# A change to a kernel

A Trainium2 kernel in raw Bass. Each change is traced through the code before it is run; then its result is given, and at the end why.

## The inputs

From the reference program:

~~~python
kernel_name = 'mk_dlrm_tower_d1_rec_r8_8c864c'
~~~

The reference program's inputs, by name, type and shape:

~~~text
dense_ctx: float32 [2048, 16]
ids: int32 [2048, 27]
tbl_0: float32 [12500, 128]
tbl_1: float32 [1000, 128]
tbl_2: float32 [1250, 128]
tbl_3: float32 [1000, 128]
tbl_4: float32 [1000, 128]
tbl_5: float32 [12500, 128]
tbl_6: float32 [1000, 128]
tbl_7: float32 [12500, 128]
tbl_8: float32 [125000, 128]
tbl_9: float32 [1000, 128]
tbl_10: float32 [1250, 128]
tbl_11: float32 [12500, 128]
tbl_12: float32 [1250, 128]
tbl_13: float32 [1250, 128]
tbl_14: float32 [12500, 128]
tbl_15: float32 [1000, 128]
tbl_16: float32 [1250, 128]
tbl_17: float32 [1250, 128]
tbl_18: float32 [1250, 128]
tbl_19: float32 [1000, 128]
tbl_20: float32 [1000, 128]
tbl_21: float32 [1000, 128]
tbl_22: float32 [12500, 128]
tbl_23: float32 [12500, 128]
tbl_24: float32 [1250, 128]
tbl_25: float32 [12500, 128]
tbl_26: float32 [1250, 128]
W_top1: float32 [367, 512]
b_top1: float32 [512]
W_top2: float32 [512, 256]
b_top2: float32 [256]
W_top3: float32 [256, 1]
~~~

## The kernel

This version passes the check below. Lines that stand in the diff are not repeated here, as marked.

~~~python
from contextlib import ExitStack
import concourse.bass as bass
from concourse import mybir
F32 = mybir.dt.float32
F16 = mybir.dt.float16
BF16 = mybir.dt.bfloat16
I32 = mybir.dt.int32
ALU = mybir.AluOpType
ACT = mybir.ActivationFunctionType
P = 128
BATCH = 2048
FEATS = 27
DIM = 128
DENSE = 16
HID1, HID2 = 512, 256
# ... lines 16 to 22 stand in the diff
OH_ROWS = 1000
CHUNKS = 8
OH_P = OH_ROWS // CHUNKS
PARTS = 3
GATHERED = [f for f in range(FEATS) if f not in OH_FEATS]
NG = len(GATHERED)
FPB = 4
BANKS = [GATHERED[k:k + FPB] for k in range(0, NG, FPB)]
NB = len(BANKS)
SPM, MPU = 4, 4
QUAD = 32
RUN = COLS // SPM
UNITS = P // SPM // MPU
# ... lines 36 to 53 stand in the diff
        if out and f == out[-1][1] + out[-1][2]:
            out[-1][2] += 1
# ... lines 56 to 63 stand in the diff
    return NB * j + (NB * t + k) // 2
def turns_of(j, t, half):
# ... lines 66 to 81 stand in the diff
    eng.wait_ge(sem, value)
def dlrm(nc, inp, z_dram, y_dram):
    with ExitStack() as ctx:
        def sb(name, shape, dt=F32):
            return ctx.enter_context(nc.sbuf_tensor(name, shape, dt))
        def bank(name):
            return ctx.enter_context(nc.psum_tensor(name, [P, 512], F32))
        def sem(name):
            return ctx.enter_context(nc.semaphore(name))
        ids = sb("ids", [P, TILES, FEATS], I32)
        ids_all = sb("ids_all", [P, PAIRS, TILES * FEATS], I32)
        ids16 = sb("ids16", [P, PAIRS, TILES * FEATS], F16)
        rows = [sb(f"rows{t}", [P, NG, DIM]) for t in range(TILES)]
        embT = sb("embT", [P, TILES, P, QUAD])
        raw = [sb(f"raw{i}", [P, CHUNKS, DIM]) for i in range(4)]
        table = [sb(f"table{x}", [P, CHUNKS, PARTS, DIM], BF16) for x in range(len(OH_FEATS))]
        row_ids = sb("row_ids", [P, CHUNKS], I32)
        row_idsf = sb("row_idsf", [P, CHUNKS])
        spread = [sb(f"spread{i}", [P, 2, COLS], F16) for i in range(STEPS)]
# ... lines 101 to 106 stand in the diff
        ident = sb("ident", [P, P])
        ident16 = sb("ident16", [P, P], F16)
        dense = sb("dense", [P, TILES, DENSE])
        w1 = sb("w1", [P, len(KROWS), HID1])
        w2 = sb("w2", [P, M1, HID2])
        w3 = sb("w3", [P, M2])
        b1 = sb("b1", [P, M1])
        b2 = sb("b2", [P, M2])
        ps_turn = [bank(f"ps_turn{i}") for i in range(2)]
        ps_dot = [bank(f"ps_dot{i}") for i in range(2)]
        ps_mlp = [bank(f"ps_mlp{i}") for i in range(2)]
        ps_spread = bank("ps_spread")
        ps_pick = bank("ps_pick")
        ids_loaded = [sem(f"ids_loaded{t}") for t in range(TILES)]
        ids_all_loaded = sem("ids_all_loaded")
        ids16_ready = sem("ids16_ready")
        rows_free = sem("rows_free")
        gathered = [[sem(f"gathered{t}_{k}") for k in range(NB)] for t in range(TILES)]
        turned = [sem(f"turned{i}") for i in range(2)]
        turn_taken = [sem(f"turn_taken{i}") for i in range(2)]
        raw_loaded = [sem(f"raw_loaded{i}") for i in range(4)]
        part_ready = [sem(f"part_ready{i}") for i in range(len(OH_FEATS))]
        rest_ready = [sem(f"rest_ready{i}") for i in range(len(OH_FEATS))]
        spread_done = sem("spread_done")
        spread_taken = sem("spread_taken")
        onehot_ready = sem("onehot_ready")
        picked = sem("picked")
        pick_taken = sem("pick_taken")
        dotted = [sem(f"dotted{i}") for i in range(2)]
# ... lines 136 to 141 stand in the diff
        l2_done = sem("l2_done")
        l3_done = sem("l3_done")
        mlp_taken = [sem(f"mlp_taken{i}") for i in range(2)]
        y_stored = sem("y_stored")
        ident_zero = sem("ident_zero")
        ident_ready = sem("ident_ready")
        ident16_ready = sem("ident16_ready")
        row_ids_made = sem("row_ids_made")
        row_ids_ready = sem("row_ids_ready")
        w1_zero = sem("w1_zero")
        tails_zero = sem("tails_zero")
        w1_loaded = sem("w1_loaded")
        w2_loaded = sem("w2_loaded")
        w3_loaded = sem("w3_loaded")
# ... lines 156 to 161 stand in the diff
            nc.gpsimd.memset(ident[:, :], 0.0).then_inc(ident_zero, 1)
            pool.wait_ge(ident_zero, 1)
            nc.gpsimd.affine_select(out=ident[:, :], in_=ident[:, :], compare_op=ALU.not_equal, fill=1.0,
# ... lines 165 to 170 stand in the diff
                    for k, feats in enumerate(BANKS):
                        if not isinstance(j, int):
                            pool.wait_ge(turned[turn_half(t, k)], turns_before(j - 1, t, k) + 1)
                            pool.sem_inc(rows_free, 1)
                        for f in feats:
                            nc.gpsimd.indirect_dma_start(
                                rows[t][:, GATHERED.index(f), :], None, inp[f"tbl_{f}"],
                                bass.IndirectOffsetOnAxis(ap=ids[:, t, f:f + 1], axis=0),
                            ).then_inc(gathered[t][k], 16)
            gather_pair(0)
            with pool.Fori(1, PAIRS) as j:
                gather_pair(j)
        @block.sync
        def _(sp):
            def load_ids(j, t):
                sp.dma_start(ids[:, t, :], ids_v[j, :, t, :]).then_inc(ids_loaded[t], 16)
            def load_dense(j):
                wait_if(sp, dense_turned, j)
                sp.dma_start(dense[:, :, :], dense_v[j]).then_inc(dense_loaded, 16)
            def refill_ids(j):
                for t in range(TILES):
                    sp.wait_ge(turned[turn_half(t, NB - 1)], turns_before(j, t, NB - 1) + 1)
                    load_ids(j + 1, t)
# ... lines 194 to 207 stand in the diff
            for x, f in enumerate(OH_FEATS):
                if x >= 4:
                    sp.wait_ge(part_ready[x - 4], PARTS)
                sp.dma_start(raw[x % 4][0:OH_P, :, :],
# ... lines 212 to 221 stand in the diff
            for m in range(M2):
                sp.dma_start(b2[:, m:m + 1], inp["b_top2"][m * P:(m + 1) * P].rearrange("(p o) -> p o", o=1)).then_inc(bias_loaded, 16)
                sp.dma_start(w3[:, m:m + 1], inp["W_top3"][m * P:(m + 1) * P, :]).then_inc(w3_loaded, 16)
            refill_ids(0)
            bounce(0)
            with sp.Fori(1, PAIRS - 1) as j:
                refill_ids(j)
# ... lines 229 to 236 stand in the diff
            half = turn_half(t, k)
            eng.wait_ge(turned[half], turns_before(j, t, k) + 1)
            for at, f, n in runs(BANKS[k]):
                last = copy(embT[:, t, :, f:f + n].rearrange("d p f -> d f p"),
                            ps_turn[half][:, at * P:(at + n) * P].rearrange("d (f p) -> d f p", f=n))
            last.then_inc(turn_taken[half], 1)
# ... lines 243 to 255 stand in the diff
            def take_spread(j, step):
                act.wait_ge(spread_done, STEPS * j + step + 1)
                n = len(ONEHOT[step])
                nc.scalar.copy(spread[step][:, 0:n, :],
                               ps_spread[:, 0:n * COLS].rearrange("p (x c) -> p x c", x=n)).then_inc(spread_taken, 1)
            def take_picked(j, step):
                act.wait_ge(picked, STEPS * j + step + 1)
                feats = ONEHOT[step]
                n = len(feats)
                by = feats[-1] - feats[0] if n > 1 else 1
                for t in range(TILES):
                    last = nc.scalar.copy(
# ... lines 268 to 301 stand in the diff
                if mlp:
                    layer1(j - 1, 3)
                dots_unit(j, 1, 2)
                if mlp:
                    layer2(j - 1, 0)
                dots_unit(j, 1, 4)
                if mlp:
                    layer2(j - 1, 1)
                dots_unit(j, 1, 6)
# ... lines 311 to 349 stand in the diff
            nc.vector.tensor_copy(row_idsf[:, :], row_ids[:, :]).then_inc(row_ids_ready, 1)
            dve.wait_ge(ids_all_loaded, 16)
            nc.vector.tensor_copy(ids16[:, :, :], ids_all[:, :, :]).then_inc(ids16_ready, 1)
            dve.wait_ge(row_ids_ready, 1)
            def make_onehot(j, step):
                dve.wait_ge(spread_taken, STEPS * j + step + 1)
                for i in range(len(ONEHOT[step])):
                    for c in range(CHUNKS):
# ... lines 358 to 387 stand in the diff
                    make_onehot(j + 1, 0)
# ... lines 389 to 413 stand in the diff
                wait_if(pe, spread_taken, STEPS * j + step)
                for i, f in enumerate(ONEHOT[step]):
                    for t in range(TILES):
                        at = (i * TILES + t) * P
                        one = ids16[:, bass.ds(j, 1), t * FEATS + f].to_broadcast([P, P])
                        last = nc.tensor.matmul(ps_spread[:, at:at + P], one, ident16[:, :], start=True, stop=True)
                last.then_inc(spread_done, 1)
            def pick(j, x):
                step, i = divmod(x, 2)
                if i == 0:
                    wait_if(pe, pick_taken, STEPS * j + step)
                pe.wait_ge(onehot_ready, len(OH_FEATS) * j + x + 1)
                if isinstance(j, int):
                    pe.wait_ge(part_ready[x], PARTS)
                for c in range(CHUNKS):
                    for part in range(PARTS):
                        last = nc.tensor.matmul(ps_pick[:, i * COLS:(i + 1) * COLS], table[x][0:OH_P, c, part, :],
                                                onehot[x][0:OH_P, c, :], start=(c == 0 and part == 0),
                                                stop=(c == CHUNKS - 1 and part == PARTS - 1))
                if x == TABLES[step][-1]:
                    last.then_inc(picked, 1)
            def turn(j, t, k):
                half = turn_half(t, k)
                pe.wait_ge(gathered[t][k], 16 * len(BANKS[k]) * (j + 1))
                wait_if(pe, turn_taken[half], turns_before(j, t, k))
                for i, f in enumerate(BANKS[k]):
                    last = nc.tensor.transpose(ps_turn[half][:, i * P:(i + 1) * P],
                                               rows[t][:, GATHERED.index(f), :], ident[:, :])
                last.then_inc(turned[half], 1)
            def dot(j, t, u):
                if u == 0:
                    for half in range(2):
                        pe.wait_ge(turn_taken[half], turns_of(j, t, half))
                    pe.wait_ge(pick_taken, STEPS * (j + 1))
                wait_if(pe, dot_taken[u % 2], dots_until(j, t) + u // 2)
                for m in range(MPU):
                    q = u * MPU + m
                    left = embT[:, t, q * SPM:(q + 1) * SPM, :].rearrange("d s f -> d (s f)")[:, 0:M_DOT]
# ... lines 452 to 494 stand in the diff
                dot(j, 1, 1)
                if mlp:
                    layer1(j - 1, 3)
                dot(j, 1, 2)
                dot(j, 1, 3)
                if mlp:
                    layer2(j - 1, 0)
                dot(j, 1, 4)
                dot(j, 1, 5)
                if mlp:
                    layer2(j - 1, 1)
                dot(j, 1, 6)
                dot(j, 1, 7)
                if ahead:
                    spread_ids(j + 1, 0)
                if mlp:
                    layer3(j - 1)
            def pair(j, ahead):
                spread_ids(j, 1)
# ... lines 514 to 543 stand in the diff
            pe.wait_ge(w3_loaded, 16 * M2)
# ... lines 545 to 556 stand in the diff
    import concourse.bacc as _bacc
    from concourse import mybir as _mybir
    from concourse.bass_utils import run_bass_kernel_spmd as _run
    nc = _bacc.Bacc("TRN2", target_bir_lowering=False, num_devices=1)
    arrays, aps = {}, {}
    for name in _INS:
# ... lines 563 to 569 stand in the diff
    return r.results[0]["out_0_dram"]
~~~

## The check

Each version is built for the chip and then run in the instruction-level simulator with its race detector on. The run must end, and the outputs must be finite and agree with the reference within bounds. A version can fail by a data race, a semaphore race, a deadlock, NaN or inf, wrong values, a read of memory that it has not written, or a refusal by the build. The simulator fills memory that was never written with NaN and refuses most reads of bytes that still belong to an earlier tile.

## Change 1, to the kernel above

~~~diff
--- before.py
+++ after.py
@@ -16,7 +16,7 @@
 TILES = 2
 COLS = TILES * P
 PAIRS = BATCH // COLS
-ONEHOT = [[3, 4], [9, 15], [19, 20]]
+ONEHOT = [[3, 4], [9, 15], [20]]
 STEPS = len(ONEHOT)
 TABLES = [range(2 * i, 2 * i + len(step)) for i, step in enumerate(ONEHOT)]
 OH_FEATS = [f for step in ONEHOT for f in step]
@@ -36,18 +36,19 @@
 I_ROWS = 28
 M_DOT = (SPM - 1) * QUAD + I_ROWS
 PJ = FEATS - 1
-STARS = [(17, 10, 28), (9, 8, 16), (1, 8, 8)]
-BASES = [0, 280, 408]
-ZROWS = 472
-ZLAST = ZROWS - 3 * P
-DENSE_AT = 96
-KROWS = [P, P, P, DENSE_AT + DENSE]
-NZDMA = SPM * len(STARS)
+BLOCKS = [[26, 24, 14], [22, 20, 16, 6], [18, 12, 10, 8, 4, 2]]
+FIRST = [0, 0, DENSE]
+DENSE_CHUNK = len(FIRST) - 1
+KROWS = [first + sum(2 * r for r in chunk) for first, chunk in zip(FIRST, BLOCKS)]
+Z_PLACES = [(r, c, FIRST[c] + sum(2 * x for x in chunk[:n]))
+            for c, chunk in enumerate(BLOCKS) for n, r in enumerate(chunk)]
+assert max(KROWS) <= P and sorted(r for r, _, _ in Z_PLACES) == list(range(2, FEATS, 2))
 M1, M2 = HID1 // P, HID2 // P
 USE_L1 = list(range(1, 1 + M1))
 USE_L2 = list(range(1 + M1, 1 + M1 + M2))
 USE_L3 = 1 + M1 + M2
 MLP_USES = USE_L3 + 1
+W1_LOADS = 2 * len(Z_PLACES) + 1
 def runs(feats):
     out = []
     for i, f in enumerate(feats):
@@ -56,8 +57,8 @@
         else:
             out.append([i, f, 1])
     return out
-def mlp_before(j, use):
-    return MLP_USES // 2 * j + use // 2
+def mlp_before(n, use):
+    return MLP_USES // 2 * n + use // 2
 def turn_half(t, k):
     return (NB * t + k) % 2
 def turns_before(j, t, k):
@@ -66,16 +67,6 @@
     return NB * j + (NB * (t + 1) - 1 - half) // 2 + 1
 def dots_until(j, t):
     return TILES * (UNITS // 2) * j + UNITS // 2 * t
-def w1_pieces():
-    for (j0, n, r), base in zip(STARS, BASES):
-        for j in range(j0, j0 + n):
-            row, left, src = base + (j - j0) * r, j, j * (j - 1) // 2
-            while left:
-                m = min(left, P - row % P)
-                yield row, src, m
-                row, left, src = row + m, left - m, src + m
-    yield 3 * P + DENSE_AT, FEATS * PJ // 2, DENSE
-W1_LOADS = len(list(w1_pieces()))
 def wait_if(eng, sem, value):
     if isinstance(value, int) and value <= 0:
         return
@@ -101,6 +92,7 @@
         onehot = [sb(f"onehot{x}", [P, CHUNKS, COLS], BF16) for x in range(len(OH_FEATS))]
         dots = sb("dots", [P, PJ, RUN])
         zT = sb("zT", [P, len(KROWS), COLS])
+        z_lastT = sb("z_lastT", [P, len(KROWS), COLS])
         h1T = sb("h1T", [P, M1, COLS])
         h2T = sb("h2T", [P, M2, COLS])
         y = sb("y", [1, BATCH])
@@ -136,6 +128,7 @@
         dot_taken = [sem(f"dot_taken{i}") for i in range(2)]
         z_stored = sem("z_stored")
         z_loaded = sem("z_loaded")
+        z_last_loaded = [sem(f"z_last_loaded{t}") for t in range(TILES)]
         dense_loaded = sem("dense_loaded")
         dense_turned = sem("dense_turned")
         l1_done = sem("l1_done")
@@ -156,6 +149,8 @@
         bias_loaded = sem("bias_loaded")
         ids_v = inp["ids"].rearrange("(j p t) f -> j p t f", p=P, t=TILES)
         dense_v = inp["dense_ctx"].rearrange("(j p t) k -> j p t k", p=P, t=TILES)
+        def columns(tile):
+            return slice(0, COLS) if tile is None else slice(tile * P, (tile + 1) * P)
         block = ctx.enter_context(nc.Block())
         @block.gpsimd
         def _(pool):
@@ -165,6 +160,7 @@
                                     base=0, pattern=[[-1, P]], channel_multiplier=1).then_inc(ident_ready, 1)
             nc.gpsimd.iota(row_ids[:, :], pattern=[[1, CHUNKS]], base=0,
                            channel_multiplier=CHUNKS).then_inc(row_ids_made, 1)
+            nc.gpsimd.memset(w1[:, :, :], 0.0).then_inc(w1_zero, 1)
             def gather_pair(j):
                 for t in range(TILES):
                     pool.wait_ge(ids_loaded[t], 16 * (j + 1))
@@ -194,14 +190,24 @@
             def bounce(j):
                 for i in range(2):
                     sp.wait_ge(dot_taken[i], dots_until(j, TILES))
+                z = z_dram[j].rearrange("(j i c) -> i j c", i=I_ROWS, c=COLS)
                 for s in range(SPM):
-                    for (j0, n, r), base in zip(STARS, BASES):
-                        dst = z_dram[j, base:base + n * r, s * RUN:(s + 1) * RUN]
-                        sp.dma_start(dst.rearrange("(j i) c -> i j c", i=r),
-                                     dots[s * QUAD:s * QUAD + r, j0 - 1:j0 - 1 + n, :]).then_inc(z_stored, 16)
-                sp.wait_ge(z_stored, 16 * NZDMA * (j + 1))
-                sp.dma_start(zT[:, 0:3, :], z_dram[j, 0:3 * P, :].rearrange("(c p) b -> p c b", p=P)).then_inc(z_loaded, 16)
-                sp.dma_start(zT[0:ZLAST, 3, :], z_dram[j, 3 * P:ZROWS, :]).then_inc(z_loaded, 16)
+                    sp.dma_start(z[:, :, s * RUN:(s + 1) * RUN],
+                                 dots[s * QUAD:s * QUAD + I_ROWS, :, :]).then_inc(z_stored, 16)
+                sp.wait_ge(z_stored, 16 * SPM * (j + 1))
+                for r, c, at in Z_PLACES:
+                    sp.dma_start(zT[at:at + 2 * r, c, :], z[0:r, r - 2:r, :]).then_inc(z_loaded, 16)
+            def bounce_tile(t):
+                for i in range(2):
+                    sp.wait_ge(dot_taken[i], dots_until(PAIRS - 1, t + 1))
+                z = z_dram[PAIRS - 1 + t][0:PJ * I_ROWS * P].rearrange("(j i c) -> i j c", i=I_ROWS, c=P)
+                for s in range(SPM):
+                    sp.dma_start(z[:, :, s * QUAD:(s + 1) * QUAD],
+                                 dots[s * QUAD:s * QUAD + I_ROWS, :, t * QUAD:(t + 1) * QUAD]).then_inc(z_stored, 16)
+                sp.wait_ge(z_stored, 16 * SPM * (PAIRS + t))
+                for r, c, at in Z_PLACES:
+                    sp.dma_start(z_lastT[at:at + 2 * r, c, columns(t)],
+                                 z[0:r, r - 2:r, :]).then_inc(z_last_loaded[t], 16)
             for t in range(TILES):
                 load_ids(0, t)
             sp.dma_start(ids_all[:, :, :], inp["ids"].rearrange("(j p t) f -> p j (t f)", p=P, t=TILES)).then_inc(ids_all_loaded, 16)
@@ -212,10 +218,13 @@
                              inp[f"tbl_{f}"].rearrange("(p c) d -> p c d", c=CHUNKS)).then_inc(raw_loaded[x % 4], 16)
                 if x == 3:
                     load_dense(0)
-                    sp.wait_ge(w1_zero, 1)
-                    for row, src, n in w1_pieces():
-                        sp.dma_start(w1[row % P:row % P + n, row // P, :],
-                                     inp["W_top1"][src:src + n, :]).then_inc(w1_loaded, 16)
+            sp.wait_ge(w1_zero, 1)
+            for r, c, at in Z_PLACES:
+                for j in (r - 1, r):
+                    first = at + j - (r - 1)
+                    sp.dma_start(w1[first:first + 2 * j - 1:2, c, :],
+                                 inp["W_top1"][j * (j - 1) // 2:j * (j - 1) // 2 + j, :]).then_inc(w1_loaded, 16)
+            sp.dma_start(w1[0:DENSE, DENSE_CHUNK, :], inp["W_top1"][FEATS * PJ // 2:, :]).then_inc(w1_loaded, 16)
             sp.dma_start(w2[:, :, :], inp["W_top2"].rearrange("(k p) n -> p k n", p=P)).then_inc(w2_loaded, 16)
             for m in range(M1):
                 sp.dma_start(b1[:, m:m + 1], inp["b_top1"][m * P:(m + 1) * P].rearrange("(p o) -> p o", o=1)).then_inc(bias_loaded, 16)
@@ -229,8 +238,9 @@
                 load_dense(j)
                 bounce(j)
             load_dense(PAIRS - 1)
-            bounce(PAIRS - 1)
-            sp.wait_ge(mlp_taken[USE_L3 % 2], mlp_before(PAIRS - 1, USE_L3) + 1)
+            for t in range(TILES):
+                bounce_tile(t)
+            sp.wait_ge(mlp_taken[USE_L3 % 2], mlp_before(PAIRS, USE_L3) + 1)
             sp.dma_start(y_dram, y[:, :]).then_inc(y_stored, 16)
             sp.wait_ge(y_stored, 16)
         def take_turned(eng, copy, j, t, k):
@@ -243,13 +253,13 @@
         def take_dots(eng, copy, j, t, u):
             half = u % 2
             if t == 0 and u < 2:
-                wait_if(eng, z_stored, 16 * NZDMA * j)
+                wait_if(eng, z_stored, 16 * SPM * j)
             eng.wait_ge(dotted[half], dots_until(j, t) + u // 2 + 1)
             src = ps_dot[half][:, :].rearrange("p (q c) -> p q c", q=MPU)
             for s in range(SPM):
                 at = slice(s * QUAD, s * QUAD + I_ROWS)
-                out = dots[at, :, :].rearrange("p j (q t) -> p q j t", t=TILES)
-                last = copy(out[:, u * MPU:(u + 1) * MPU, :, t], src[at, :, s * PJ:(s + 1) * PJ])
+                first = t * QUAD + u * MPU
+                last = copy(dots[at, :, first:first + MPU].rearrange("p j q -> p q j"), src[at, :, s * PJ:(s + 1) * PJ])
             last.then_inc(dot_taken[half], 1)
         @block.scalar
         def _(act):
@@ -268,34 +278,38 @@
                         embT[:, t, :, feats[0]:feats[-1] + 1:by].rearrange("d p f -> d f p"),
                         ps_pick[:, 0:n * COLS].rearrange("d (f t p) -> d t f p", f=n, t=TILES)[:, t, :, :])
                 last.then_inc(pick_taken, 1)
-            def layer1(j, m):
+            def layer1(n, m, tile=None):
                 half = USE_L1[m] % 2
-                act.wait_ge(l1_done, M1 * j + m + 1)
-                nc.scalar.activation(h1T[:, m, :], ps_mlp[half][:, 0:COLS], ACT.Relu,
+                cols = columns(tile)
+                act.wait_ge(l1_done, M1 * n + m + 1)
+                nc.scalar.activation(h1T[:, m, cols], ps_mlp[half][:, cols], ACT.Relu,
                                      bias=b1[:, m:m + 1]).then_inc(mlp_taken[half], 1)
-            def layer2(j, m):
+            def layer2(n, m, tile=None):
                 half = USE_L2[m] % 2
-                act.wait_ge(l2_done, M2 * j + m + 1)
-                nc.scalar.activation(h2T[:, m, :], ps_mlp[half][:, 0:COLS], ACT.Relu,
+                cols = columns(tile)
+                act.wait_ge(l2_done, M2 * n + m + 1)
+                nc.scalar.activation(h2T[:, m, cols], ps_mlp[half][:, cols], ACT.Relu,
                                      bias=b2[:, m:m + 1]).then_inc(mlp_taken[half], 1)
             def turned_bank(j, t, k):
                 take_turned(act, nc.scalar.copy, j, t, k)
             def dots_unit(j, t, u):
                 take_dots(act, nc.scalar.copy, j, t, u)
-            def split_tables(step):
-                for part in range(PARTS):
-                    for x in TABLES[step]:
-                        if part == 0:
-                            act.wait_ge(raw_loaded[x % 4], 16 * (x // 4 + 1))
-                        else:
-                            act.wait_ge(rest_ready[x], part)
-                        nc.scalar.copy(table[x][0:OH_P, :, part, :], raw[x % 4][0:OH_P, :, :]).then_inc(part_ready[x], 1)
+            def table_part(step, part):
+                for x in TABLES[step]:
+                    if part == 0:
+                        act.wait_ge(raw_loaded[x % 4], 16 * (x // 4 + 1))
+                    else:
+                        act.wait_ge(rest_ready[x], part)
+                    nc.scalar.copy(table[x][0:OH_P, :, part, :], raw[x % 4][0:OH_P, :, :]).then_inc(part_ready[x], 1)
             def second_half(j, mlp, ahead):
+                if mlp:
+                    layer1(j - 1, 0)
+                dots_unit(j, 0, 0)
+                if mlp:
+                    layer1(j - 1, 1)
                 for k in range(0, NB, 2):
-                    dots_unit(j, 0, k)
+                    dots_unit(j, 0, k + 2)
                     turned_bank(j, 1, k)
-                for u in range(NB, UNITS, 2):
-                    dots_unit(j, 0, u)
                 if mlp:
                     layer1(j - 1, 2)
                 dots_unit(j, 1, 0)
@@ -311,39 +325,44 @@
                 if ahead:
                     take_spread(j + 1, 0)
             def pair(j, ahead):
+                take_spread(j, 1)
                 turned_bank(j, 0, 0)
-                take_spread(j, 1)
-                turned_bank(j, 0, 2)
                 take_spread(j, 2)
                 take_picked(j, 0)
+                turned_bank(j, 0, 2)
+                take_picked(j, 1)
                 turned_bank(j, 0, 4)
-                take_picked(j, 1)
-                layer1(j - 1, 0)
                 take_picked(j, 2)
-                layer1(j - 1, 1)
                 second_half(j, True, ahead)
             for step in range(STEPS):
                 take_spread(0, step)
-            for step in range(STEPS):
-                split_tables(step)
-            for step in range(STEPS):
-                take_picked(0, step)
-            for k in range(0, NB, 2):
+            table_part(0, 0)
+            table_part(1, 0)
+            for part in range(1, PARTS):
+                table_part(0, part)
+            table_part(2, 0)
+            take_picked(0, 0)
+            for part in range(1, PARTS):
+                table_part(1, part)
+            take_picked(0, 1)
+            turned_bank(0, 0, 0)
+            for part in range(1, PARTS):
+                table_part(2, part)
+            for k in range(2, NB, 2):
                 turned_bank(0, 0, k)
+            take_picked(0, 2)
             act.wait_ge(bias_loaded, 16 * (M1 + M2))
             second_half(0, False, True)
             with act.Fori(1, PAIRS - 1) as j:
                 pair(j, True)
             pair(PAIRS - 1, False)
-            for m in range(M1):
-                layer1(PAIRS - 1, m)
-            for m in range(M2):
-                layer2(PAIRS - 1, m)
+            for t in range(TILES):
+                for m in range(M1):
+                    layer1(PAIRS - 1 + t, m, t)
+                for m in range(M2):
+                    layer2(PAIRS - 1 + t, m, t)
         @block.vector
         def _(dve):
-            nc.vector.memset(w1[:, :, :], 0.0).then_inc(w1_zero, 1)
-            nc.vector.memset(embT[:, :, :, FEATS:], 0.0).then_inc(tails_zero, 1)
-            nc.vector.memset(zT[ZLAST // QUAD * QUAD:P, 3, :], 0.0).then_inc(tails_zero, 1)
             dve.wait_ge(ident_ready, 1)
             nc.vector.tensor_copy(ident16[:, :], ident[:, :]).then_inc(ident16_ready, 1)
             dve.wait_ge(row_ids_made, 1)
@@ -358,30 +377,40 @@
                         last = nc.vector.tensor_scalar(onehot[2 * step + i][0:OH_P, c, :], spread[step][0:OH_P, i, :],
                                                        row_idsf[0:OH_P, c:c + 1], None, ALU.is_equal)
                     last.then_inc(onehot_ready, 1)
-            def take_dense(j):
-                dve.wait_ge(dense_turned, j + 1)
-                nc.vector.tensor_copy(zT[DENSE_AT:DENSE_AT + DENSE, 3, :].rearrange("k (s q t) -> k t q s", s=SPM, t=TILES),
-                                      ps_mlp[0][0:DENSE, 0:COLS].rearrange("k (t q s) -> k t q s", t=TILES, s=SPM)).then_inc(mlp_taken[0], 1)
-            def take_y(j):
-                dve.wait_ge(l3_done, j + 1)
-                nc.vector.tensor_copy(y[:, bass.ds(j * COLS, COLS)].rearrange("o (q s t) -> o s q t", s=SPM, t=TILES),
-                                      ps_mlp[1][0:1, 0:COLS].rearrange("o (s q t) -> o s q t", s=SPM, t=TILES)).then_inc(mlp_taken[1], 1)
+            def take_dense(n, tile=None):
+                dve.wait_ge(dense_turned, n + 1)
+                cols = columns(tile)
+                if tile is None:
+                    out = zT[0:DENSE, DENSE_CHUNK, cols].rearrange("k (s t q) -> k t q s", s=SPM, t=TILES)
+                    src = ps_mlp[0][0:DENSE, cols].rearrange("k (t q s) -> k t q s", t=TILES, s=SPM)
+                else:
+                    out = z_lastT[0:DENSE, DENSE_CHUNK, cols].rearrange("k (s q) -> k q s", s=SPM)
+                    src = ps_mlp[0][0:DENSE, cols].rearrange("k (q s) -> k q s", s=SPM)
+                nc.vector.tensor_copy(out, src).then_inc(mlp_taken[0], 1)
+            def take_y(n, tile=None):
+                dve.wait_ge(l3_done, n + 1)
+                cols = columns(tile)
+                if tile is None:
+                    out = y[:, bass.ds(n * COLS, COLS)].rearrange("o (q s t) -> o s t q", s=SPM, t=TILES)
+                    src = ps_mlp[1][0:1, cols].rearrange("o (s t q) -> o s t q", s=SPM, t=TILES)
+                else:
+                    out = y[:, BATCH - COLS:].rearrange("o (q s t) -> o t s q", s=SPM, t=TILES)[:, tile, :, :]
+                    src = ps_mlp[1][0:1, cols].rearrange("o (s q) -> o s q", s=SPM)
+                nc.vector.tensor_copy(out, src).then_inc(mlp_taken[1], 1)
             def turned_bank(j, t, k):
                 take_turned(dve, nc.vector.tensor_copy, j, t, k)
             def dots_unit(j, t, u):
                 take_dots(dve, nc.vector.tensor_copy, j, t, u)
-            def table_rests(step):
-                for part in range(PARTS - 1):
-                    for x in TABLES[step]:
-                        dve.wait_ge(part_ready[x], part + 1)
-                        nc.vector.tensor_tensor(raw[x % 4][0:OH_P, :, :], raw[x % 4][0:OH_P, :, :],
-                                                table[x][0:OH_P, :, part, :], ALU.subtract).then_inc(rest_ready[x], 1)
+            def table_rest(step, part):
+                for x in TABLES[step]:
+                    dve.wait_ge(part_ready[x], part + 1)
+                    nc.vector.tensor_tensor(raw[x % 4][0:OH_P, :, :], raw[x % 4][0:OH_P, :, :],
+                                            table[x][0:OH_P, :, part, :], ALU.subtract).then_inc(rest_ready[x], 1)
             def second_half(j, mlp, ahead):
+                dots_unit(j, 0, 1)
                 for k in range(1, NB, 2):
-                    dots_unit(j, 0, k)
+                    dots_unit(j, 0, k + 2)
                     turned_bank(j, 1, k)
-                for u in range(NB + 1, UNITS, 2):
-                    dots_unit(j, 0, u)
                 for u in range(1, UNITS, 2):
                     dots_unit(j, 1, u)
                 if ahead:
@@ -389,25 +418,32 @@
                 if mlp:
                     take_y(j - 1)
             def pair(j, ahead):
+                make_onehot(j, 1)
                 turned_bank(j, 0, 1)
-                make_onehot(j, 1)
+                make_onehot(j, 2)
                 turned_bank(j, 0, 3)
-                make_onehot(j, 2)
                 turned_bank(j, 0, 5)
                 take_dense(j - 1)
                 second_half(j, True, ahead)
-            for step in range(STEPS):
-                make_onehot(0, step)
-            for step in range(STEPS):
-                table_rests(step)
+            make_onehot(0, 0)
+            table_rest(0, 0)
+            table_rest(0, 1)
+            make_onehot(0, 1)
+            table_rest(1, 0)
+            table_rest(1, 1)
+            make_onehot(0, 2)
+            table_rest(2, 0)
+            table_rest(2, 1)
+            nc.vector.memset(embT[:, :, :, FEATS:], 0.0).then_inc(tails_zero, 1)
             for k in range(1, NB, 2):
                 turned_bank(0, 0, k)
             second_half(0, False, True)
             with dve.Fori(1, PAIRS - 1) as j:
                 pair(j, True)
             pair(PAIRS - 1, False)
-            take_dense(PAIRS - 1)
-            take_y(PAIRS - 1)
+            for t in range(TILES):
+                take_dense(PAIRS - 1 + t, t)
+                take_y(PAIRS - 1 + t, t)
         @block.tensor
         def _(pe):
             def spread_ids(j, step):
@@ -452,43 +488,58 @@
                     right = embT[:, t, q * SPM:(q + 1) * SPM, 1:FEATS]
                     last = nc.tensor.matmul(ps_dot[u % 2][0:M_DOT, m * P:m * P + SPM * PJ], left, right, start=True, stop=True)
                 last.then_inc(dotted[u % 2], 1)
-            def turn_dense(j):
-                pe.wait_ge(dense_loaded, 16 * (j + 1))
-                for t in range(TILES):
+            def turn_dense(n, tile=None):
+                if tile is None:
+                    pe.wait_ge(dense_loaded, 16 * (n + 1))
+                else:
+                    pe.wait_ge(dense_loaded, 16 * PAIRS)
+                for t in range(TILES) if tile is None else [tile]:
                     last = nc.tensor.transpose(ps_mlp[0][0:DENSE, t * P:(t + 1) * P], dense[:, t, :], ident[:, :])
                 last.then_inc(dense_turned, 1)
-            def layer1(j, m):
+            def layer1(n, m, tile=None):
                 half = USE_L1[m] % 2
+                cols = columns(tile)
                 if m == 0:
-                    pe.wait_ge(z_loaded, 32 * (j + 1))
-                    pe.wait_ge(mlp_taken[0], mlp_before(j, 0) + 1)
+                    if tile is None:
+                        pe.wait_ge(z_loaded, 16 * len(Z_PLACES) * (n + 1))
+                    else:
+                        pe.wait_ge(z_last_loaded[tile], 16 * len(Z_PLACES))
+                    pe.wait_ge(mlp_taken[0], mlp_before(n, 0) + 1)
                 else:
-                    pe.wait_ge(mlp_taken[half], mlp_before(j, USE_L1[m]))
+                    pe.wait_ge(mlp_taken[half], mlp_before(n, USE_L1[m]))
+                z = zT if tile is None else z_lastT
                 for c, k in enumerate(KROWS):
-                    last = nc.tensor.matmul(ps_mlp[half][:, 0:COLS], w1[0:k, c, m * P:(m + 1) * P], zT[0:k, c, :],
+                    last = nc.tensor.matmul(ps_mlp[half][:, cols], w1[0:k, c, m * P:(m + 1) * P], z[0:k, c, cols],
                                             start=(c == 0), stop=(c == len(KROWS) - 1))
                 last.then_inc(l1_done, 1)
-            def layer2(j, m):
+            def layer2(n, m, tile=None):
                 half = USE_L2[m] % 2
+                cols = columns(tile)
                 if m == 0:
                     for use in USE_L1[-2:]:
-                        pe.wait_ge(mlp_taken[use % 2], mlp_before(j, use) + 1)
+                        pe.wait_ge(mlp_taken[use % 2], mlp_before(n, use) + 1)
                 for c in range(M1):
-                    last = nc.tensor.matmul(ps_mlp[half][:, 0:COLS], w2[:, c, m * P:(m + 1) * P], h1T[:, c, :],
+                    last = nc.tensor.matmul(ps_mlp[half][:, cols], w2[:, c, m * P:(m + 1) * P], h1T[:, c, cols],
                                             start=(c == 0), stop=(c == M1 - 1))
                 last.then_inc(l2_done, 1)
-            def layer3(j):
+            def layer3(n, tile=None):
+                cols = columns(tile)
                 for use in USE_L2:
-                    pe.wait_ge(mlp_taken[use % 2], mlp_before(j, use) + 1)
+                    pe.wait_ge(mlp_taken[use % 2], mlp_before(n, use) + 1)
                 for c in range(M2):
-                    last = nc.tensor.matmul(ps_mlp[USE_L3 % 2][0:1, 0:COLS], w3[:, c:c + 1], h2T[:, c, :],
+                    last = nc.tensor.matmul(ps_mlp[USE_L3 % 2][0:1, cols], w3[:, c:c + 1], h2T[:, c, cols],
                                             start=(c == 0), stop=(c == M2 - 1))
                 last.then_inc(l3_done, 1)
             def second_half(j, mlp, ahead):
-                for u in range(UNITS):
-                    dot(j, 0, u)
-                    if u < NB:
-                        turn(j, 1, u)
+                if mlp:
+                    layer1(j - 1, 0)
+                dot(j, 0, 0)
+                dot(j, 0, 1)
+                if mlp:
+                    layer1(j - 1, 1)
+                for k in range(NB):
+                    dot(j, 0, k + 2)
+                    turn(j, 1, k)
                 if mlp:
                     layer1(j - 1, 2)
                 dot(j, 1, 0)
@@ -514,30 +565,30 @@
                 turn(j, 0, 0)
                 turn(j, 0, 1)
                 pick(j, 0)
+                spread_ids(j, 2)
+                pick(j, 1)
                 turn(j, 0, 2)
                 turn(j, 0, 3)
-                spread_ids(j, 2)
-                pick(j, 1)
+                pick(j, 2)
+                pick(j, 3)
                 turn(j, 0, 4)
                 turn(j, 0, 5)
-                pick(j, 2)
-                pick(j, 3)
                 turn_dense(j - 1)
-                layer1(j - 1, 0)
-                pick(j, 4)
-                pick(j, 5)
-                layer1(j - 1, 1)
+                for x in TABLES[2]:
+                    pick(j, x)
                 second_half(j, True, ahead)
             pe.wait_ge(ident_ready, 1)
             pe.wait_ge(ident16_ready, 1)
-            pe.wait_ge(tails_zero, 2)
             pe.wait_ge(ids16_ready, 1)
             for step in range(STEPS):
                 spread_ids(0, step)
-            for x in range(len(OH_FEATS)):
+            for x in [*TABLES[0], *TABLES[1]]:
                 pick(0, x)
             for k in range(NB):
                 turn(0, 0, k)
+            for x in TABLES[2]:
+                pick(0, x)
+            pe.wait_ge(tails_zero, 1)
             second_half(0, False, True)
             pe.wait_ge(w1_loaded, 16 * W1_LOADS)
             pe.wait_ge(w2_loaded, 16)
@@ -545,12 +596,13 @@
             with pe.Fori(1, PAIRS - 1) as j:
                 pair(j, True)
             pair(PAIRS - 1, False)
-            turn_dense(PAIRS - 1)
-            for m in range(M1):
-                layer1(PAIRS - 1, m)
-            for m in range(M2):
-                layer2(PAIRS - 1, m)
-            layer3(PAIRS - 1)
+            for t in range(TILES):
+                turn_dense(PAIRS - 1 + t, t)
+                for m in range(M1):
+                    layer1(PAIRS - 1 + t, m, t)
+                for m in range(M2):
+                    layer2(PAIRS - 1 + t, m, t)
+                layer3(PAIRS - 1 + t, t)
 _INS = ["dense_ctx", "ids"] + [f"tbl_{f}" for f in range(FEATS)] + ["W_top1", "b_top1", "W_top2", "b_top2", "W_top3"]
 def kernel(**inputs):
     import numpy as _np
@@ -563,7 +615,7 @@
         a = _np.ascontiguousarray(inputs[name])
         arrays[f"in_{name}_dram"] = a
         aps[name] = nc.dram_tensor(f"in_{name}_dram", a.shape, _mybir.dt.from_np(a.dtype), kind="ExternalInput").ap()
-    z = nc.dram_tensor("z_dram", (PAIRS, ZROWS, COLS), _mybir.dt.float32).ap()
+    z = nc.dram_tensor("z_dram", (PAIRS + 1, PJ * I_ROWS * COLS), _mybir.dt.float32).ap()
     y = nc.dram_tensor("out_0_dram", (BATCH, 1), _mybir.dt.float32, kind="ExternalOutput").ap()
     dlrm(nc, aps, z, y.rearrange("b o -> o b"))
     r = _run(nc, [arrays], core_ids=[0])
~~~

### Trace

1. Hunks in order:
- `ONEHOT` drops 19.
- `BLOCKS`, `FIRST`, `KROWS` and `Z_PLACES` replace the stars; `w1_pieces` goes.
- `z_lastT`, `z_last_loaded` and `columns` are added.
- The `w1` memset moves to Pool.
- `bounce` is rewritten and `bounce_tile` added; w1 loads become stepped; the SP tail changes.
- `take_dots` uses column order (t q).
- ACT, DVE and PE get tile arguments, a new startup order and new pair orders.
- `tails_zero` has one increment.
- `z_dram` is (9, 26*28*256).

2. Feature counts. `OH_FEATS` = 3, 4, 9, 15, 20, so NG = 22 and the banks are five of 4 and one of 2, NB = 6. `gathered` waits use `len(BANKS[k])`. `TABLES` = [0,1], [2,3], [4]. For x=4, `divmod` gives step 2, i=0, and it is `TABLES[2][-1]`, so `picked` is raised. `take_picked` with n=1 uses by=1 and slice 20:21. Per partition, rows gain 1 KiB and z_lastT 3 KiB; one table (6), one onehot (4), zT (1) and w1 (2) shrink, so space falls.

3. Do the blocks fit? 2*(26+24+14)=128, 2*(22+20+16+6)=128, 16+2*54=124. Every even r from 2 to 26 occurs once. `zT[at:at+2*r]` takes `z[0:r, r-2:r]`, so row at+2i+jj holds pair (i, r-1+jj). w1 row `first = at + j-(r-1)`, step 2, j rows, gives the same mapping. For j=r-1, row i=r-1 (a diagonal) keeps w1=0 and meets a finite z. For r=2, j=1 the slice at:at+1:2 is one row. `W1_LOADS` = 27 = 26 + the dense load. All K rows of zT are written: 124 = 16 dense + 108.

4. Are those DMA operands legal? The destination is [2r,256], the source [r,2,256]: equal element counts, same flattened order, unequal shapes. The SBUF side walks partitions in dim 0 only, which is what the Trainium skill's DMA page requires; w1's step of two partitions is also in dim 0. The printed lines do not show whether the builder compares shapes, so some risk of refusal remains.

5. Column order. `first = t * QUAD + u * MPU` puts a sample at s*64+t*32+q in z. Dense: output (s t q), source (t q s), both viewed k t q s, with p=4q+s. y: source (s t q), output batch offset (q s t) = 2p+t, matching `ids_v`. Tile form: z_lastT column t*128+s*32+q; the dense output (s q) and y's `[:, tile, :, :]` agree.

6. z_stored. Pairs 0 to 6 add 64 each. `bounce_tile(0)` waits 16*4*8=512, t=1 waits 576: exact totals. `take_dots` at j=7 waits 448, all stores of pair 6. z_dram indices are 7 and 8, within 9 rows. Does tile 1's evacuation race with the tile 0 store of `dots`? The store reads run columns 0 to 31 and the copies write 32 to 63, so the bytes are disjoint.

7. zT reuse. `bounce(j)` loads after both `dot_taken` reach 8(j+1). Those need dot(j,1,6) and dot(j,1,7), issued after layer1(j-1,3); the tensor page states that matmuls complete in program order. The tail uses z_lastT, with a fresh destination and one semaphore per tile. Dense rows 0 to 15 do not overlap `at` ≥ 16 in chunk 2.

8. MLP semaphores. MLP_USES=8, so each half gets 4 increments per n. n runs 0 to 8, total 36; SP waits mlp_before(8,7)+1=36. dense_turned also reaches 9, and dense_loaded reaches 128 from eight loads. layer1(n,0) writes half 1 after waiting only on half 0: is y(n-1) out? DVE runs take_y(n-1) before take_dense(n), and DVE is strict FIFO, so `mlp_taken[0]` ≥ 4n+1 implies it. This holds at n=7 and n=8. turn_dense(8) follows layer3(7), which waited for both layer 2 uses, so half 0 is free. h1T and h2T are rewritten only after the later PE layer, behind the earlier layer's readers.

9. Startup, where a cycle is the question. ACT: three spreads, part 0 of tables 0 to 3, then parts 1 and 2 of step 0 against DVE table_rest(0,0),(0,1), which follow make_onehot(0,0). SP loads table 4 once part_ready[0]=3, reached before ACT's table_part(2,0). pick(0,0..1) then needs onehot 2 and parts 3: present. ACT take_picked(0,0), table_part(1,1..2); DVE table_rest(1,0),(1,1), with make_onehot(0,1) already done. pick(0,2..3) passes after pick_taken 1. ACT takes turn 0; PE turn 1 uses the other half. DVE's table_rest(2,1) needs ACT's part 1 of table 4, issued directly after turn 0. Then DVE clears tails and takes 1, 3, 5. PE reaches pick(0,4), with onehot 5 and part_ready[4]=3. No cycle forms.

10. Tails. The memset of embT features 27 to 31 is disjoint from the other engines' copies, and PE waits `tails_zero` ≥ 1 before any dot. Pool's w1 memset raises w1_zero, SP waits for it, and PE waits 16*27 before pair 1. GpSimd may write SBUF.

11. Middle pair, j=3. PE: spread 1, turns 0 and 1, pick 0, spread 2, pick 1. ACT: spread 1, turn 0, spread 2, picked 0. DVE: onehot 1, turn 1, onehot 2, turns 3 and 5. pick(3,2) needs onehot 18, from make_onehot(3,1). pick(3,4) needs 20 from step 2 and pick_taken 11 from take_picked(3,1), which precedes ACT turn 4. spread[step] is rewritten after PE picks of the previous pair waited for its onehot; onehot is rewritten after those picks. Orders agree.

12. Second half. PE issues dots 0 and 1, then dot k+2 with turn k for k 0 to 5, covering units 2 to 7. ACT takes 0,2,4,6 and DVE 1,3,5,7 with matching turns. layer1(j-1,0) needs bounce(j-1) and take_dense(j-1), both earlier in their queues. Neither waits on this half.

13. Weighing: counts, layouts and orders all close. The riskiest new access is the tile 0 store of `dots` beside tile 1 writes, closed by `t * QUAD:(t + 1) * QUAD`; the remaining doubt is the unequal-shape DMA at build. The forecast is a pass.

Verdict before the run: it passes the check (chance of passing: 88 in 100).

### Result

The version passed the check.

## Why change 1 passed

A near version failed with a data race:

~~~text
RaceCondition: Single-core race (core 0)
WRITE(zT) without proper synchronization with prior op READ(zT) which is PE instruction #2036, but this WRITE is only synchronized with PE instructions through #2022. The current op is SDMA packets on HWDGE queue of SP (qSPDynamicHW) engines 0,1,2,3,4,5,6,7,8,9,10,11,12 (#189 on engine 0).
Prior Instruction I-2444 :  PE Matmult wait:S[mlp_taken0]>=26 out=[dt.float32@ps_mlp0_set:[[512, 128], [1, 256]]] in=[dt.float32@zT_set:[[768, 128], [1, 256]], dt.float32@w1_set+384:[[1536, 128], [1, 128]]] start_tensor_calc=True stop_tensor_calc=False tile_size=(128, 128) tile_position=(0, 0) 
[cut]
~~~

From that version to this one (the hunks that bear on the fault; one other is left out):

~~~diff
--- before.py
+++ after.py
@@ -93,4 +93,5 @@
         dots = sb("dots", [P, PJ, RUN])
         zT = sb("zT", [P, len(KROWS), COLS])
+        z_lastT = sb("z_lastT", [P, len(KROWS), COLS])
         h1T = sb("h1T", [P, M1, COLS])
         h2T = sb("h2T", [P, M2, COLS])
@@ -205,5 +207,6 @@
                 sp.wait_ge(z_stored, 16 * SPM * (PAIRS + t))
                 for r, c, at in Z_PLACES:
-                    sp.dma_start(zT[at:at + 2 * r, c, columns(t)], z[0:r, r - 2:r, :]).then_inc(z_loaded, 16)
+                    sp.dma_start(z_lastT[at:at + 2 * r, c, columns(t)],
+                                 z[0:r, r - 2:r, :]).then_inc(z_last_loaded[t], 16)
             for t in range(TILES):
                 load_ids(0, t)
@@ -382,5 +385,5 @@
                     src = ps_mlp[0][0:DENSE, cols].rearrange("k (t q s) -> k t q s", t=TILES, s=SPM)
                 else:
-                    out = zT[0:DENSE, DENSE_CHUNK, cols].rearrange("k (s q) -> k q s", s=SPM)
+                    out = z_lastT[0:DENSE, DENSE_CHUNK, cols].rearrange("k (s q) -> k q s", s=SPM)
                     src = ps_mlp[0][0:DENSE, cols].rearrange("k (q s) -> k q s", s=SPM)
                 nc.vector.tensor_copy(out, src).then_inc(mlp_taken[0], 1)
@@ -498,10 +501,14 @@
                 cols = columns(tile)
                 if m == 0:
-                    pe.wait_ge(z_loaded, 16 * len(Z_PLACES) * (n + 1))
+                    if tile is None:
+                        pe.wait_ge(z_loaded, 16 * len(Z_PLACES) * (n + 1))
+                    else:
+                        pe.wait_ge(z_last_loaded[tile], 16 * len(Z_PLACES))
                     pe.wait_ge(mlp_taken[0], mlp_before(n, 0) + 1)
                 else:
                     pe.wait_ge(mlp_taken[half], mlp_before(n, USE_L1[m]))
+                z = zT if tile is None else z_lastT
                 for c, k in enumerate(KROWS):
-                    last = nc.tensor.matmul(ps_mlp[half][:, cols], w1[0:k, c, m * P:(m + 1) * P], zT[0:k, c, cols],
+                    last = nc.tensor.matmul(ps_mlp[half][:, cols], w1[0:k, c, m * P:(m + 1) * P], z[0:k, c, cols],
                                             start=(c == 0), stop=(c == len(KROWS) - 1))
                 last.then_inc(l1_done, 1)
~~~

The easiest place to break was the early load of the last pair's z. `bounce_tile(0)` waits for `dots_until(PAIRS - 1, 1)` = 60 on each `dot_taken`. That covers only tile 0's dots of pair 7. PE issues `layer1(6, 2)` and `layer1(6, 3)` after those dots, and both read all 256 columns of `zT`. `layer1(6, 3)` even follows `dot(7, 1, 1)`.

The passing version sends this load to fresh bytes: `z_lastT[at:at + 2 * r, c, columns(t)]`. PE reads them through `z = zT if tile is None else z_lastT`, after its own `z_last_loaded[tile]`.

The near version wrote `zT[at:at + 2 * r, c, columns(t)]`. The message's reader waits `mlp_taken0` >= 26 with `w1_set+384`. `mlp_before(6, 4)` = 24 + 2 = 26 and m = 3 starts at column 384, so it is the first matmul of `layer1(6, 3)`. The unordered writer is an SP DMA into `zT`, likely one of `bounce_tile(0)`.

Ordinary `bounce(j)` keeps `zT` safe. Its wait for 8(j+1) needs `dot(j, 1, 6)` and `dot(j, 1, 7)`, behind `layer1(j-1, 3)`, and the tensor engine page has matmuls complete in program order. The deciding rule, from the message, is that a write must be synchronized with the earlier read of the same bytes.

The trace in hindsight. The forecast was right. Step 7 decided it: it closed `zT` reuse by the full `dot_taken` wait and by "The tail uses z_lastT, with a fresh destination". It did not spell out that tile 0's wait of 60 leaves `layer1(6, 2)` and `layer1(6, 3)` uncovered. Step 13 ranked the `dots` store as riskiest, whereas the near version failed at `zT`.

The recounts hold: 27 w1 loads, z_stored 448, 512 and 576, 36 increments per `mlp_taken`, and onehot 18 and 20.

Step 4 left the DMA's unequal shapes open, with the deciding builder rule unprinted; the pass settles that the builder accepts them and the values agree in the simulator. Behaviour on the chip is not run.

To carry over. When a tail is split so that a DMA refills a buffer after only part of the last pair's work, find every earlier matmul that still reads that buffer and check where it stands in PE order against the increment the DMA waits for. If one stands later, the refill needs other bytes or a later wait, or the matmul an earlier place in PE order.
